# Startup of the fused Mamba, FFN and layernorm kernel: load order and load semaphores, first-chunk projections over two PSUM banks, and the order of prologue work on all five engines

A Trainium2 kernel in raw Bass, reviewed for correctness before it was run.

## The reference

~~~python
import numpy as np
import jax
import jax.numpy as jnp
def _softmax(x, axis=-1):
    return jax.nn.softmax(x, axis=axis)
def _gelu(x):
    return jax.nn.gelu(x, approximate=True)
def _silu(x):
    return jax.nn.silu(x)
def _sigmoid(x):
    return jax.nn.sigmoid(x)
def _layernorm(x, axis=-1, eps=1e-05):
    m = jnp.mean(x, axis=axis, keepdims=True)
    v = jnp.var(x, axis=axis, keepdims=True)
    return (x - m) / jnp.sqrt(v + eps)
def _scatter_add(tgt, idx, src, axis=0):
    return tgt.at[idx].add(src)
def _segment_sum(src, seg, n):
    return jax.ops.segment_sum(src, seg, n)
kernel_name = 'mk_seq_postln_d1_jaxref_r4_10acc4'
def setup_inputs(seed: int=0):
    np.random.seed(seed)
    _w = jnp.asarray
    def _L0_attn_setup():
        import jax, jax.numpy as jnp
        import numpy as np
        D_MODEL = 256
        D_STATE = 16
        D_CONV = 4
        EXPAND = 2
        D_INNER = EXPAND * D_MODEL
        DT_RANK = D_MODEL // 16
        BATCH = 4
        SEQ = 512
        key = jax.random.key(seed)
        ks = jax.random.split(key, 9)
        s = lambda k, shape, sc: jax.random.normal(k, shape, jnp.float32) * sc
        x = s(ks[0], (BATCH, SEQ, D_MODEL), 1.0)
        W_in = s(ks[1], (2 * D_INNER, D_MODEL), D_MODEL ** (-0.5))
        conv_w = s(ks[2], (D_INNER, D_CONV), D_CONV ** (-0.5))
        conv_b = s(ks[3], (D_INNER,), 0.02)
        W_xproj = s(ks[4], (DT_RANK + 2 * D_STATE, D_INNER), D_INNER ** (-0.5))
        W_dt = s(ks[5], (D_INNER, DT_RANK), DT_RANK ** (-0.5))
        b_dt = jax.random.uniform(ks[6], (D_INNER,), jnp.float32, -4.0, -1.0)
        A_log = jnp.log(jnp.tile(jnp.arange(1, D_STATE + 1, dtype=jnp.float32), (D_INNER, 1)))
        D_skip = jnp.ones((D_INNER,), jnp.float32)
        W_out = s(ks[7], (D_MODEL, D_INNER), D_INNER ** (-0.5))
        return dict(x=x, W_in=W_in, conv_w=conv_w, conv_b=conv_b, W_xproj=W_xproj, W_dt=W_dt, b_dt=b_dt, A_log=A_log, D_skip=D_skip, W_out=W_out)
    _L0_attn_in = _L0_attn_setup()
    def _L0_ffn_setup():
        import jax, jax.numpy as jnp
        import numpy as np
        DIM = 256
        HIDDEN = 768
        SCALE = 1.0 / 127.0
        def _dequant(w_int, dtype):
            return w_int.astype(dtype) * jnp.asarray(SCALE, dtype)
        key = jax.random.key(seed)
        k_x, k_g, k_u, k_d = jax.random.split(key, 4)
        x = jax.random.normal(k_x, (4, 512, DIM), dtype=jnp.float32)
        w_gate = jax.random.randint(k_g, (HIDDEN, DIM), -127, 128, dtype=jnp.int32)
        w_up = jax.random.randint(k_u, (HIDDEN, DIM), -127, 128, dtype=jnp.int32)
        w_down = jax.random.randint(k_d, (DIM, HIDDEN), -127, 128, dtype=jnp.int32)
        return {'x': x, 'w_gate': w_gate, 'w_up': w_up, 'w_down': w_down}
    _L0_ffn_in = _L0_ffn_setup()
    _d = {'L0_attn_x': _L0_attn_in['x'], 'L0_attn_W_in': _L0_attn_in['W_in'], 'L0_attn_conv_w': _L0_attn_in['conv_w'], 'L0_attn_conv_b': _L0_attn_in['conv_b'], 'L0_attn_W_xproj': _L0_attn_in['W_xproj'], 'L0_attn_W_dt': _L0_attn_in['W_dt'], 'L0_attn_b_dt': _L0_attn_in['b_dt'], 'L0_attn_A_log': _L0_attn_in['A_log'], 'L0_attn_D_skip': _L0_attn_in['D_skip'], 'L0_attn_W_out': _L0_attn_in['W_out'], 'L0_ffn_w_gate': _L0_ffn_in['w_gate'], 'L0_ffn_w_up': _L0_ffn_in['w_up'], 'L0_ffn_w_down': _L0_ffn_in['w_down']}
    _x0 = _d['L0_attn_x']
    _d['L0_attn_x'] = jax.random.normal(jax.random.fold_in(jax.random.key(seed), 1), (8, 1024, 256), dtype=_x0.dtype)
    del _x0
    return _d
def reference(L0_attn_x, L0_attn_W_in, L0_attn_conv_w, L0_attn_conv_b, L0_attn_W_xproj, L0_attn_W_dt, L0_attn_b_dt, L0_attn_A_log, L0_attn_D_skip, L0_attn_W_out, L0_ffn_w_gate, L0_ffn_w_up, L0_ffn_w_down):
    def _L0_attn_ref(x, W_in, conv_w, conv_b, W_xproj, W_dt, b_dt, A_log, D_skip, W_out):
        import jax, jax.numpy as jnp
        import numpy as np
        D_MODEL = 256
        D_STATE = 16
        D_CONV = 4
        EXPAND = 2
        D_INNER = EXPAND * D_MODEL
        DT_RANK = D_MODEL // 16
        BATCH = 4
        SEQ = 512
        silu = jax.nn.silu
        xz = jnp.einsum('bld,ed->ble', x, W_in)
        xi, z = jnp.split(xz, 2, axis=-1)
        K = conv_w.shape[1]
        L = xi.shape[1]
        xpad = jnp.pad(xi, ((0, 0), (K - 1, 0), (0, 0)))
        xc = sum((xpad[:, k:k + L, :] * conv_w[:, k] for k in range(K)))
        u = silu(xc + conv_b)
        dbl = jnp.einsum('blc,ec->ble', u, W_xproj)
        dt = jax.nn.softplus(jnp.einsum('blr,cr->blc', dbl[..., :DT_RANK], W_dt) + b_dt)
        Bs = dbl[..., DT_RANK:DT_RANK + D_STATE]
        Cs = dbl[..., DT_RANK + D_STATE:]
        A = -jnp.exp(A_log)
        def step(h, inp):
            dt_t, B_t, C_t, u_t = inp
            dA = jnp.exp(dt_t[:, :, None] * A)
            h = h * dA + (dt_t * u_t)[:, :, None] * B_t[:, None, :]
            y = jnp.einsum('bcs,bs->bc', h, C_t)
            return (h, y)
        h0 = jnp.zeros((x.shape[0], D_INNER, D_STATE), x.dtype)
        xs = (jnp.swapaxes(dt, 0, 1), jnp.swapaxes(Bs, 0, 1), jnp.swapaxes(Cs, 0, 1), jnp.swapaxes(u, 0, 1))
        _, ys = jax.lax.scan(step, h0, xs)
        y = jnp.swapaxes(ys, 0, 1) + u * D_skip
        y = y * silu(z)
        return jnp.einsum('blc,dc->bld', y, W_out)
    def _L0_ffn_ref(x, w_gate, w_up, w_down):
        import jax, jax.numpy as jnp
        import numpy as np
        DIM = 256
        HIDDEN = 768
        SCALE = 1.0 / 127.0
        def _dequant(w_int, dtype):
            return w_int.astype(dtype) * jnp.asarray(SCALE, dtype)
        wg = _dequant(w_gate, x.dtype)
        wu = _dequant(w_up, x.dtype)
        wd = _dequant(w_down, x.dtype)
        gate = jnp.einsum('bsd,hd->bsh', x, wg)
        up = jnp.einsum('bsd,hd->bsh', x, wu)
        h = jax.nn.silu(gate) * up
        return jnp.einsum('bsh,dh->bsd', h, wd)
    x = L0_attn_x
    x = _layernorm(x + _L0_attn_ref(x, L0_attn_W_in, L0_attn_conv_w, L0_attn_conv_b, L0_attn_W_xproj, L0_attn_W_dt, L0_attn_b_dt, L0_attn_A_log, L0_attn_D_skip, L0_attn_W_out), axis=-1)
    x = _layernorm(x + _L0_ffn_ref(x, L0_ffn_w_gate, L0_ffn_w_up, L0_ffn_w_down), axis=-1)
    return x
_drawn_inputs = setup_inputs
def setup_inputs(seed=0):
    import zlib
    import numpy as np
    out = dict(_drawn_inputs(seed))
    spreads = {'L0_attn_D_skip': (1.0, 0.2)}
    factors = {'L0_attn_conv_b': 4.852}
    for name, (base, spread) in spreads.items():
        noise = np.random.default_rng([zlib.crc32(name.encode()), seed]).standard_normal(out[name].shape)
        drawn = base * np.exp(spread * noise) if base else spread * noise
        out[name] = jnp.asarray(drawn.astype(out[name].dtype))
    for name, factor in factors.items():
        out[name] = (out[name] * factor).astype(out[name].dtype)
    return out
~~~

## The kernel before

This version passed the check below.

Parts that the change does not touch are left out, as marked.

~~~python
from contextlib import ExitStack
import concourse.bass as bass
from concourse import mybir
P = 128
T = 512
TB = T // P
TS = 32
DM = 256
DI = 512
CB = DI // P
N = 16
R = 16
KW = 4
HD = 768
HB = HD // P
DH = DM // P
EPS = 1e-5
QUADS = CB * N // 4
STEPS = CB * N
EXP_LN_SET = "natural_log_exp_and_others"
ALU = mybir.AluOpType
ACT = mybir.ActivationFunctionType
F32 = mybir.dt.float32
I32 = mybir.dt.int32
PE_SIDE = {
# ... lines 26 to 37 left out
ACT_SIDE = {
# ... lines 39 to 47 left out
SILU_QUAD = 4
SILU_ORDER = [
# ... lines 50 to 55 left out
DVE_SIDE = {
# ... lines 57 to 70 left out
class Chunk:
# ... lines 72 to 75 left out
    @property
    def parity(self):
        return self.half % 2
    def count(self, per, i):
        return self.row * (2 * per) + (self.half * per + i)
    def tokens(self):
        return self.row * (2 * T) + self.half * T
def wait(eng, sem, value):
    if not isinstance(value, int) or value > 0:
        eng.wait_ge(sem, value)
def decay_bank(parity, i):
    return (i + parity) % 3
def decay_before(parity, i):
    if i >= 3:
        return i - 3
    bank = decay_bank(parity, i)
    return max(j for j in range(STEPS) if decay_bank(1 - parity, j) == bank) - STEPS
def mamba_ffn(nc, x, xT, W_inT, conv_w, conv_b, W_xT, W_dtT, b_dt, A_log, D_skip, W_outT,
              w_gT, w_uT, w_dT, out):
    ROWS = x.shape[0] // (2 * T)
    bc_dram = nc.dram_tensor("bc_scratch", [2 * N, T], F32, kind="Internal").ap()
    with ExitStack() as ctx:
        def sb(name, shape, dt=F32):
            return ctx.enter_context(nc.sbuf_tensor(name, shape, dt))
        def pb(name):
            return ctx.enter_context(nc.psum_tensor(name, [P, 512], F32))
        def sem(name):
            return ctx.enter_context(nc.semaphore(name))
# ... lines 104 to 120 left out
        spare = sb("spare", [P, 1])
        xt = sb("xt", [P, 2, DH, T])
        res = sb("res", [P, TB, DM])
        xi = sb("xi", [P, 2, KW - 1 + T])
        hist = sb("hist", [P, CB, KW - 1])
        acc = sb("acc", [P, CB, T])
        u = sb("u", [P, 2, CB, T])
        dt = sb("dt", [P, CB, T])
        dtu = sb("dtu", [P, CB, T])
        sz = sb("sz", [P, TB, DI])
        b_all = sb("b_all", [P, N, T])
        c_col = sb("c_col", [P, 4, N])
        diag_c = sb("diag_c", [P, 4, N, TS])
        dbl = sb("dbl", [R + 2 * N, T])
        drive = sb("drive", [P, 4, 2, T])
        h = sb("h", [P, 2, T, 4])
        state = sb("state", [P, STEPS])
        hT = sb("hT", [P, 4, T])
        yg = sb("yg", [P, TB, DI])
        hid = sb("hid", [P, HB, T])
        stats = sb("stats", [P, 2, TB, 6])
        mv = sb("mv", [P, 2, TB, 2])
        var = sb("var", [P, 2, TB])
        rstd = sb("rstd", [P, 2, TB])
        decay = [pb(f"decay{i}") for i in range(3)]
        tp = [pb(f"tp{i}") for i in range(2)]
        yb = pb("yb")
        bx = pb("bx")
        by = pb("by")
        l_w = sem("l_w"); l_xt = [sem("l_xt0"), sem("l_xt1")]; l_res = sem("l_res")
        st_bc = sem("st_bc"); l_c = sem("l_c"); l_b = [sem(f"l_b{g}") for g in range(4)]
        st_out = sem("st_out")
        p_t = sem("p_t"); p_y = sem("p_y"); p_xi = sem("p_xi"); p_z = sem("p_z"); p_x = sem("p_x")
        p_dt = sem("p_dt"); p_gT = sem("p_gT"); p_out = sem("p_out"); p_x1T = sem("p_x1T")
        p_gate = sem("p_gate"); p_up = sem("p_up"); p_down = sem("p_down")
        a_da = sem("a_da"); a_ev = sem("a_ev"); a_xi = sem("a_xi"); a_u = sem("a_u"); a_z = sem("a_z")
        a_sz = sem("a_sz"); a_dbl = sem("a_dbl"); a_e = sem("a_e"); a_ln = sem("a_ln")
        a_gT = sem("a_gT"); a_x1T = sem("a_x1T"); a_th = sem("a_th"); a_set = sem("a_set")
        v_h = sem("v_h"); v_st = sem("v_st"); v_yg = sem("v_yg"); v_conv = sem("v_conv")
        v_xb = sem("v_xb"); v_mn = sem("v_mn"); v_dt = sem("v_dt"); v_dtu = sem("v_dtu")
        v_r1 = sem("v_r1"); v_s1 = sem("v_s1"); v_x1 = sem("v_x1"); v_gs = sem("v_gs")
        v_hid = sem("v_hid"); v_r2 = sem("v_r2"); v_s2 = sem("v_s2"); v_o = sem("v_o")
        v_set = sem("v_set")
        g_set = sem("g_set"); g_dr = sem("g_dr"); g_dc = sem("g_dc")
        g_n = [sem("g_n1"), sem("g_n2")]
        loads = [
            (w_in[:, :, :], W_inT.rearrange("(a p) n -> p a n", p=P)),
            (w_x[:, :, :], W_xT.rearrange("(a p) n -> p a n", p=P)),
            (w_dt[:, :], W_dtT),
            (w_out[:, :, :], W_outT.rearrange("(a p) n -> p a n", p=P)),
            (w_g[:, :, :].bitcast(I32), w_gT.rearrange("(a p) n -> p a n", p=P)),
            (w_u[:, :, :].bitcast(I32), w_uT.rearrange("(a p) n -> p a n", p=P)),
            (w_d[:, :, :].bitcast(I32), w_dT.rearrange("(a p) n -> p a n", p=P)),
            (cw[:, :, :], conv_w.rearrange("(a p) n -> p a n", p=P)),
            (cbias[:, :], conv_b),
            (bdt[:, :], b_dt),
            (dsk[:, :], D_skip),
            (a_neg[:, :, :], A_log.rearrange("(a p) n -> p a n", p=P)),
        ]
        ALL_LOADED = 16 * len(loads)
        SETUP_V = 8
        block = ctx.enter_context(nc.Block())
        @block.sync
        def _(eng):
            def load_xt(k):
                eng.dma_start(xt[:, k.parity, :, :],
                              xT[:, bass.ds(k.tokens(), T)].rearrange("(a p) t -> p a t", p=P))\
                   .then_inc(l_xt[k.parity], 16)
            def spread_bc(k):
                wait(eng, a_dbl, k.count(2, 2))
                eng.dma_start(bc_dram, dbl[R:R + 2 * N, :]).then_inc(st_bc, 16)
                wait(eng, st_bc, k.count(16, 16))
                for n in range(N):
                    g, s = n // 4, n % 4
                    eng.dma_start(c_col[s:P - 3 + s:4, g, :], bc_dram[N + n, :].rearrange("(b t) -> t b", t=TS),
                                  allow_slow_non_contiguous=True).then_inc(l_c, 16)
            def load_b(g):
                src = bc_dram[4 * g:4 * g + 4, :].rearrange("(o n) t -> o n t", o=1)
                eng.dma_start(b_all[:, 4 * g:4 * g + 4, :], src.to_broadcast([P, 4, T]))\
                   .then_inc(l_b[g], 16)
            def store(k):
                wait(eng, v_o, k.count(4, 4))
                eng.dma_start(out[bass.ds(k.tokens(), T), :].rearrange("(a p) d -> p a d", p=P),
                              res[:, :, :]).then_inc(st_out, 16)
            def load_res(k):
                wait(eng, st_out, k.count(16, 0))
                eng.dma_start(res[:, :, :],
                              x[bass.ds(k.tokens(), T), :].rearrange("(a p) d -> p a d", p=P))\
                   .then_inc(l_res, 16)
            def chunk(k, tail, head, more, late=True):
                if late:
                    store(k + -2)
                if tail:
                    load_res(k + -1)
                if head:
                    spread_bc(k + 1)
                if more:
                    if tail:
                        wait(eng, p_up, k.count(6, 0))
                    else:
                        wait(eng, p_z, k.count(4, 4))
                    load_xt(k + 2)
                if head:
                    for g in range(4):
                        wait(eng, g_dr, k.count(32, 24 + 2 * g + 2))
                        load_b(g)
            for dst, src in loads:
                eng.dma_start(dst, src).then_inc(l_w, 16)
            load_xt(Chunk(0, 0))
            load_xt(Chunk(0, 1))
            spread_bc(Chunk(0, 0))
            for g in range(4):
                load_b(g)
            for half in range(2):
                chunk(Chunk(0, half), half == 1, True, True, False)
            with eng.Fori(1, ROWS - 1) as row:
                for half in range(2):
                    chunk(Chunk(row, half), True, True, True)
            for half in range(2):
                chunk(Chunk(ROWS - 1, half), True, half == 0, False)
            kl = Chunk(ROWS - 1, 1)
            store(kl + -1)
# ... lines 243 to 246 left out
        def _(eng):
            def drive_unit(k, j):
# ... lines 249 to 252 left out
                if j % 16 == 0:
                    wait(eng, v_dtu, k.count(2, j // 16 + 1))
                src = dtu[:, cb, :].rearrange("p (o t) -> p o t", o=1).to_broadcast([P, 2, T])
                nc.gpsimd.tensor_tensor(drive[:, j % 4, :, :], src, b_all[:, n:n + 2, :],
                                        ALU.mult).then_inc(g_dr, 1)
            def diagonals(k, g):
                if g == 0:
                    wait(eng, l_c, k.count(16 * N, 16 * N))
                wait(eng, p_y, k.count(64, -64 + 4 * (12 + g) + 4))
                mask = of_token[:, :].rearrange("p (o t) -> p o t", o=1).to_broadcast([P, N, TS])
                col = c_col[:, g, :].rearrange("p (b o) -> p b o", o=1).to_broadcast([P, N, TS])
                nc.gpsimd.tensor_tensor(diag_c[:, g, :, :], mask, col, ALU.mult).then_inc(g_dc, 1)
            def inverse_std(k, norm):
                wait(eng, (v_s1, v_s2)[norm], k.count(8, 8))
                nc.gpsimd.tensor_tensor(var[:, norm, :], mv[:, norm, :, 1], eps[:, :], ALU.add)\
                  .then_inc(g_n[norm], 1)
                eng.wait_ge(g_n[norm], k.count(2, 1))
                nc.gpsimd.tensor_tensor(rstd[:, norm, :], var[:, norm, :], half_neg[:, :], ALU.pow)\
                  .then_inc(g_n[norm], 1)
            def chunk(k, tail, head, late=True):
                for q in range(QUADS):
                    drive_unit(k, 2 * q)
                    drive_unit(k, 2 * q + 1)
                    if q == 1 and late:
                        inverse_std(k + -2, 1)
                    if q == 4 and tail:
                        inverse_std(k + -1, 0)
                    if q in (0, 1):
                        diagonals(k, q + 2)
                    if q in (14, 15) and head:
                        diagonals(k + 1, q - 14)
            nc.gpsimd.memset(ident[:, :], 0.0).then_inc(g_set, 1)
            nc.gpsimd.memset(half_neg[:, :], -0.5).then_inc(g_set, 1)
            nc.gpsimd.memset(eps[:, :], EPS).then_inc(g_set, 1)
            nc.gpsimd.memset(of_token[:, :], 1.0).then_inc(g_set, 1)
            eng.wait_ge(g_set, 4)
            nc.gpsimd.affine_select(out=ident[:, :], in_=ident[:, :], compare_op=ALU.not_equal, fill=1.0,
                                    base=0, pattern=[[-1, P]], channel_multiplier=1).then_inc(g_set, 1)
            eng.wait_ge(g_set, 5)
            for base, sign in ((0, 1), (3, -1)):
                nc.gpsimd.affine_select(out=of_token[:, :], in_=of_token[:, :], compare_op=ALU.is_ge,
                                        fill=0.0, base=base, pattern=[[-4 * sign, TS]],
                                        channel_multiplier=sign).then_inc(g_set, 1)
                eng.wait_ge(g_set, 6 if sign > 0 else 7)
            diagonals(Chunk(0, 0), 0)
            diagonals(Chunk(0, 0), 1)
            for half in range(2):
                chunk(Chunk(0, half), half == 1, True, False)
            with eng.Fori(1, ROWS - 1) as row:
                for half in range(2):
                    chunk(Chunk(row, half), True, True)
            for half in range(2):
                chunk(Chunk(ROWS - 1, half), True, half == 0)
            inverse_std(Chunk(ROWS - 1, 0), 1)
            inverse_std(Chunk(ROWS - 1, 1), 0)
            inverse_std(Chunk(ROWS - 1, 1), 1)
        @block.scalar
        def _(eng):
            act = nc.scalar.activation
            def decay_step(k, i):
                cb, n = i // N, i % N
                wait(eng, v_h, k.count(STEPS, decay_before(k.parity, i) + 1))
                if i % 32 == 0:
                    wait(eng, v_dt, k.count(2, i // 32 + 1))
                act(decay[decay_bank(k.parity, i)][:, :], dt[:, cb, :], ACT.Exp,
                    scale=a_neg[:, cb, n:n + 1]).then_inc(a_da, 1)
            def evacuate(k, g):
                wait(eng, p_t, k.count(64, g + 1))
                wait(eng, p_y, k.count(64, g - 3))
                act(hT[:, g % 4, :], tp[g % 2][:, :], ACT.Copy).then_inc(a_ev, 1)
            def copy_xi(k, cb):
                wait(eng, p_xi, k.count(4, cb + 1))
                if cb >= 2:
                    wait(eng, v_conv, k.count(24, 6 * (cb - 1)))
                else:
                    wait(eng, v_dt, k.count(2, 0))
                act(xi[:, cb % 2, KW - 1:], bx[:, :], ACT.Copy).then_inc(a_xi, 1)
            def copy_z(k, tb):
                wait(eng, p_z, k.count(4, tb + 1))
                wait(eng, v_yg, k.count(4, 0))
                act(sz[:, tb, :], bx[:, :], ACT.Copy).then_inc(a_z, 1)
            def silu_u(k, cb):
                wait(eng, v_conv, k.count(24, 6 * (cb + 1)))
                wait(eng, p_y, k.count(64, -64))
                act(u[:, k.parity, cb, :], acc[:, cb, :], ACT.Silu).then_inc(a_u, 1)
            def silu_z(k, tb):
                eng.wait_ge(a_z, k.count(4, tb + 1))
                act(sz[:, tb, :], sz[:, tb, :], ACT.Silu).then_inc(a_sz, 1)
            def copy_dbl(k):
                wait(eng, p_x, k.count(1, 1))
                wait(eng, st_bc, k.count(16, 0))
                for b in range(2):
                    act(dbl[:, b * T // 2:(b + 1) * T // 2], bx[b * P // 2:b * P // 2 + R + 2 * N, 0:T // 2],
                        ACT.Copy).then_inc(a_dbl, 1)
            def softplus_log(k, half):
                tmp = xi[:, :, 0:T]
                wait(eng, v_mn, k.count(2, half + 1))
                act(tmp, tmp, ACT.Exp).then_inc(a_e, 1)
                eng.wait_ge(a_e, k.count(2, half + 1))
                act(tmp, tmp, ACT.Ln, bias=1.0).then_inc(a_ln, 1)
            def copy_gT(k, cb):
                wait(eng, p_gT, k.count(4, cb + 1))
                act(hid[:, cb, :], by[:, :], ACT.Copy).then_inc(a_gT, 1)
            def copy_x1T(k, dh):
                wait(eng, p_x1T, k.count(2, dh + 1))
                act(xt[:, (k.parity + 1) % 2, dh, :], by[:, :], ACT.Copy).then_inc(a_x1T, 1)
            def tanh_gate(k, m):
                wait(eng, p_gate, k.count(6, m + 1))
                act(hid[:, m, :], bx[:, :], ACT.Tanh, scale=0.5).then_inc(a_th, 1)
            def side(k, q, j, tail, head):
                for what, i in ACT_SIDE.get((q, j), []):
# ... lines 364 to 379 left out
            def decays(k, q, j, head):
# ... lines 381 to 383 left out
                elif head:
                    decay_step(k + 1, i - STEPS)
            def evacuations(k, q, j, first):
                if q >= 1:
                    evacuate(k, 4 * (q - 1) + j)
                elif not first:
                    evacuate(k + -1, 60 + j)
            def silu_quads(k, q, tail, head):
                for step in SILU_ORDER:
# ... lines 393 to 395 left out
                    if what == "hT":
                        evacuations(k, q + i // 4, i % 4, False)
                    if what == "side":
                        side(k, q + i // 4, i % 4, tail, head)
                    if what == "u" and head:
                        silu_u(k + 1, i)
                    if what == "sz":
                        silu_z(k, i)
            def chunk(k, tail, head, first=False):
                q = 0
                while q < QUADS:
                    if q == SILU_QUAD:
                        silu_quads(k, q, tail, head)
                        q += 2
                        continue
                    for j in range(4):
                        decays(k, q, j, head)
                        evacuations(k, q, j, first)
                        side(k, q, j, tail, head)
                    q += 1
            eng.wait_ge(l_w, ALL_LOADED)
            act(a_neg[:, :, :], a_neg[:, :, :], ACT.Exp).then_inc(a_set, 1)
            k0 = Chunk(0, 0)
            for cb in range(CB):
                copy_xi(k0, cb)
            for cb in range(CB):
                silu_u(k0, cb)
            copy_dbl(k0)
            nc.scalar.preload_act_table_set(EXP_LN_SET)
            for half in range(2):
                softplus_log(k0, half)
            eng.wait_ge(v_set, SETUP_V)
            decay_step(k0, 0)
            decay_step(k0, 1)
            for half in range(2):
                chunk(Chunk(0, half), half == 1, True, half == 0)
            with eng.Fori(1, ROWS - 1) as row:
                for half in range(2):
                    chunk(Chunk(row, half), True, True)
            for half in range(2):
                chunk(Chunk(ROWS - 1, half), True, half == 0)
            kl = Chunk(ROWS - 1, 1)
            for g in range(60, 64):
                evacuate(kl, g)
            for cb in range(CB):
                copy_gT(kl, cb)
            for dh in range(DH):
# ... lines 443 to 446 left out
        def _(eng):
            tt, ts, stt = nc.vector.tensor_tensor, nc.vector.tensor_scalar, nc.vector.scalar_tensor_tensor
            def scan(k, i):
                q = i // 4
# ... lines 451 to 455 left out
                start = 0.0
                if k.parity:
                    start = state[:, i:i + 1]
                    if i == 0:
# ... lines 460 to 468 left out
            def gate_y(k, cb):
                wait(eng, p_y, k.count(64, 16 * (cb + 1)))
                if cb == 0:
                    wait(eng, a_sz, k.count(4, 4))
                    wait(eng, p_gT, k.count(4, 0))
                cols = slice(cb * P, (cb + 1) * P)
                tt(yg[:, :, cols], yb[:, :].rearrange("p (a c) -> p a c", c=P), sz[:, :, cols], ALU.mult)\
                    .then_inc(v_yg, 1)
            def conv(k, cb, part):
                s = cb % 2
                done = 6 * cb
                if part == 0:
                    wait(eng, v_conv, k.count(24, done))
                    wait(eng, v_dtu, k.count(2, 0))
                    if k.parity:
                        nc.vector.tensor_copy(xi[:, s, 0:KW - 1], hist[:, cb, :]).then_inc(v_conv, 1)
                    else:
                        nc.vector.memset(xi[:, s, 0:KW - 1], 0.0).then_inc(v_conv, 1)
                    wait(eng, a_xi, k.count(4, cb + 1))
                    wait(eng, a_u, k.count(4, 0))
                    eng.wait_ge(v_conv, k.count(24, done + 1))
                    nc.vector.tensor_copy(hist[:, cb, :], xi[:, s, T:T + KW - 1])\
                      .then_inc(v_conv, 1)
                    ts(acc[:, cb, :], xi[:, s, 3:3 + T], cw[:, cb, 3:4], cbias[:, cb:cb + 1],
                       ALU.mult, ALU.add).then_inc(v_conv, 1)
                    taps = (2,)
                else:
                    taps = (1, 0)
                for tap in taps:
                    eng.wait_ge(v_conv, k.count(24, done + 5 - tap))
                    stt(acc[:, cb, :], xi[:, s, tap:tap + T], cw[:, cb, tap:tap + 1], acc[:, cb, :],
                        ALU.mult, ALU.add).then_inc(v_conv, 1)
            def add_bias(k, cb):
                wait(eng, p_dt, k.count(4, cb + 1))
                if cb == 0:
                    wait(eng, a_u, k.count(4, 4))
                ts(acc[:, cb, :], bx[:, :], bdt[:, cb:cb + 1], None, ALU.add).then_inc(v_xb, 1)
            def clamp(k, half):
                eng.wait_ge(v_xb, k.count(4, 2 * half + 2))
                if half == 1:
                    eng.wait_ge(v_dt, k.count(2, 1))
                else:
                    eng.wait_ge(v_conv, k.count(24, 24))
                ts(xi[:, :, 0:T], acc[:, 2 * half:2 * half + 2, :], 40.0, None, ALU.min).then_inc(v_mn, 1)
            def dt_half(k, half):
                two = slice(2 * half, 2 * half + 2)
                wait(eng, a_ln, k.count(2, half + 1))
                wait(eng, a_da, k.count(STEPS, -STEPS + 32 * (half + 1)))
                tt(dt[:, two, :], acc[:, two, :], xi[:, :, 0:T], ALU.max).then_inc(v_dt, 1)
                eng.wait_ge(v_dt, k.count(2, half + 1))
                wait(eng, a_u, k.count(4, 4))
                wait(eng, g_dr, k.count(32, -32 + 16 * (half + 1)))
                tt(dtu[:, two, :], dt[:, two, :], u[:, k.parity, two, :], ALU.mult).then_inc(v_dtu, 1)
            def add_and_stats(k, tb, norm, ready, bank, done, stat):
                wait(eng, ready, k.count(4, tb + 1))
                if norm == 0 and tb == 0:
                    wait(eng, l_res, k.count(16, 16))
                tt(res[:, tb, :], bank[:, 0:DM], res[:, tb, :], ALU.add).then_inc(done, 1)
                eng.wait_ge(done, k.count(4, tb + 1))
                nc.vector.bn_stats(stats[:, norm, tb, :], res[:, tb, :]).then_inc(stat, 1)
# ... lines 529 to 531 left out
            def normalise(k, norm, done):
                wait(eng, g_n[norm], k.count(2, 2))
                for tb in range(TB):
                    ts(res[:, tb, :], res[:, tb, :], mv[:, norm, tb, 0:1], rstd[:, norm, tb:tb + 1],
                       ALU.subtract, ALU.mult).then_inc(done, 1)
            def gate_silu(k, m):
                wait(eng, a_th, k.count(6, m + 1))
                stt(hid[:, m, :], hid[:, m, :], 1.0, bx[:, :], ALU.add, ALU.mult).then_inc(v_gs, 1)
            def hidden(k, m):
                wait(eng, p_up, k.count(6, m + 1))
                eng.wait_ge(v_gs, k.count(6, m + 1))
                tt(hid[:, m, :], by[:, :], hid[:, m, :], ALU.mult).then_inc(v_hid, 1)
            def side(k, q, j, tail, head, first, late):
                for what, i, *part in DVE_SIDE.get((q, j), []):
                    if what == "dt_half":
# ... lines 547 to 550 left out
                    if what == "conv" and head:
                        conv(k + 1, i, part[0])
                    if what == "gate_y":
                        if i < 3:
                            gate_y(k, i)
                        elif not first:
                            gate_y(k + -1, 3)
                    if what == "xb" and head:
                        add_bias(k + 1, i)
                    if what == "min" and head:
                        clamp(k + 1, i)
                    if what == "r1" and tail:
                        add_and_stats(k + -1, i, 0, p_out, by, v_r1, v_s1)
                    if what == "norm1" and tail:
                        normalise(k + -1, 0, v_x1)
# ... lines 566 to 569 left out
                    if what == "r2" and tail:
                        add_and_stats(k + -1, i, 1, p_down, (by, bx)[i % 2], v_r2, v_s2)
                    if what == "norm2" and late:
                        normalise(k + -2, 1, v_o)
            def chunk(k, tail, head, first=False, late=True):
                for q in range(QUADS):
                    for j in range(4):
                        scan(k, 4 * q + j)
                        side(k, q, j, tail, head, first, late)
                    if not k.parity:
                        save_state(k, q)
            eng.wait_ge(l_w, ALL_LOADED)
            for w, s in ((w_g, 1.0 / 127.0), (w_u, 1.0 / 127.0)):
                ts(w[:, :, :], w[:, :, :].bitcast(I32), s, None, ALU.mult).then_inc(v_set, 1)
            ts(w_d[:, :, :], w_d[:, :, :].bitcast(I32), 1.0 / 127.0, 0.5, ALU.mult, ALU.mult)\
                .then_inc(v_set, 1)
            eng.wait_ge(g_set, 5)
            for cb in range(CB):
                ts(diag_d[:, cb, :], ident[:, :], dsk[:, cb:cb + 1], None, ALU.mult).then_inc(v_set, 1)
            eng.wait_ge(a_set, 1)
            ts(a_neg[:, :, :], a_neg[:, :, :], -1.0, None, ALU.mult).then_inc(v_set, 1)
            k0 = Chunk(0, 0)
            for cb in range(CB):
                conv(k0, cb, 0)
                conv(k0, cb, 1)
            for cb in range(CB):
                add_bias(k0, cb)
            clamp(k0, 0)
            dt_half(k0, 0)
            clamp(k0, 1)
            for half in range(2):
                chunk(Chunk(0, half), half == 1, True, half == 0, False)
            with eng.Fori(1, ROWS - 1) as row:
                for half in range(2):
                    chunk(Chunk(row, half), True, True)
            for half in range(2):
                chunk(Chunk(ROWS - 1, half), True, half == 0)
            kl = Chunk(ROWS - 1, 1)
            normalise(kl + -1, 1, v_o)
            gate_y(kl, 3)
            for tb in range(TB):
                add_and_stats(kl, tb, 0, p_out, by, v_r1, v_s1)
            normalise(kl, 0, v_x1)
            for m in range(HB):
                gate_silu(kl, m)
                hidden(kl, m)
            for tb in range(TB):
                add_and_stats(kl, tb, 1, p_down, (by, bx)[tb % 2], v_r2, v_s2)
            normalise(kl, 1, v_o)
        @block.tensor
        def _(eng):
# ... lines 621 to 631 left out
            def skip_term(k, cb):
                wait(eng, v_yg, k.count(4, cb))
                wait(eng, a_u, k.count(4, 4))
                for tb in range(TB):
                    mm(yb[:, tb * P:(tb + 1) * P], u[:, k.parity, cb, tb * P:(tb + 1) * P],
                       diag_d[:, cb, :], start=tb == 0, stop=False, skip_group_check=True)
            def sum_states(k, g):
                q, f = g // 4, g % 4
# ... lines 640 to 644 left out
                for b in range(4):
                    last = mm(yb[b * TS:(b + 1) * TS, f * P:(f + 1) * P], diag_c[:, q % 4, 4 * f + b, :],
                              hT[:, g % 4, b * P:(b + 1) * P], start=False, stop=q % 4 == 3,
                              skip_group_check=True)
                last.then_inc(p_y, 1)
            def product(bank, pairs, done):
                for i, (lhsT, rhs) in enumerate(pairs):
                    last = mm(bank, lhsT, rhs, start=i == 0, stop=i == len(pairs) - 1)
                last.then_inc(done, 1)
            def in_xi(k, cb, tail_before):
                if cb == 0:
                    wait(eng, l_xt[k.parity], k.row * 16 + (k.half // 2 + 1) * 16)
                    if tail_before:
                        wait(eng, v_r2, k.count(4, -8))
                    else:
                        wait(eng, v_xb, k.count(4, 0))
                else:
                    wait(eng, a_xi, k.count(4, cb))
                product(bx[:, :], [(w_in[:, d, cb * P:(cb + 1) * P], xt[:, k.parity, d, :])
                                   for d in range(DH)], p_xi)
            def in_z(k, tb, head):
                if tb == 0 and head:
                    wait(eng, a_xi, k.count(4, 8))
                if tb == 0 and not head:
                    wait(eng, v_r2, k.count(4, -4))
                if tb > 0:
                    wait(eng, a_z, k.count(4, tb))
                product(bx[:, :], [(xt[:, k.parity, d, tb * P:(tb + 1) * P], w_in[:, d, DI:2 * DI])
                                   for d in range(DH)], p_z)
            def x_proj(k, z_before):
                wait(eng, a_z, z_before)
                wait(eng, a_xi, k.count(4, 4))
                wait(eng, a_u, k.count(4, 4))
                for c in range(CB):
                    for b in range(2):
                        last = mm(bx[b * P // 2:b * P // 2 + R + 2 * N, 0:T // 2], w_x[:, c, :],
                                  u[:, k.parity, c, b * T // 2:(b + 1) * T // 2],
                                  start=c == 0, stop=c == CB - 1)
                last.then_inc(p_x, 1)
            def dt_proj(k, cb):
                if cb == 0:
                    wait(eng, a_dbl, k.count(2, 2))
                else:
                    wait(eng, v_xb, k.count(4, cb))
                product(bx[:, :], [(w_dt[:, cb * P:(cb + 1) * P], dbl[0:R, :])], p_dt)
            def turn_gated(k, cb):
                wait(eng, v_yg, k.count(4, cb + 1))
                if cb == 0:
                    wait(eng, v_r2, k.count(4, -1))
                else:
                    wait(eng, a_gT, k.count(4, cb))
                for tb in range(TB):
                    last = nc.tensor.transpose(by[:, tb * P:(tb + 1) * P],
                                               yg[:, tb, cb * P:(cb + 1) * P], ident[:, :])
                last.then_inc(p_gT, 1)
            def out_proj(k, tb):
                if tb == 0:
                    wait(eng, a_gT, k.count(4, 4))
                else:
                    wait(eng, v_r1, k.count(4, tb))
                product(by[:, 0:DM], [(hid[:, c, tb * P:(tb + 1) * P], w_out[:, c, :])
                                      for c in range(CB)], p_out)
            def turn_x1(k, dh):
                if dh == 0:
                    wait(eng, v_x1, k.count(4, 4))
                else:
                    wait(eng, a_x1T, k.count(2, 1))
                for tb in range(TB):
                    last = nc.tensor.transpose(by[:, tb * P:(tb + 1) * P],
                                               res[:, tb, dh * P:(dh + 1) * P], ident[:, :])
                last.then_inc(p_x1T, 1)
            def gate_up(k, m, weight, bank, done):
                x1 = xt[:, (k.parity + 1) % 2, :, :]
                product(bank[:, :], [(weight[:, d, m * P:(m + 1) * P], x1[:, d, :])
                                     for d in range(DH)], done)
            def gate(k, m, before):
# ... lines 721 to 732 left out
            def down(k, tb):
# ... lines 734 to 737 left out
                product((by, bx)[tb % 2][:, 0:DM], [(hid[:, m, tb * P:(tb + 1) * P], w_d[:, m, :])
                                                    for m in range(HB)], p_down)
            def side(k, q, j, tail, head, tail_before):
                for what, i in PE_SIDE.get((q, j), []):
                    if what == "xi" and head:
# ... lines 743 to 745 left out
                    if what == "xproj" and head:
                        x_proj(k + 1, k.count(4, 4))
                    if what == "dt" and head:
                        dt_proj(k + 1, i)
                    if what == "gT" and tail:
                        turn_gated(k + -1, i)
# ... lines 752 to 755 left out
                    if what == "gate" and tail:
                        gate(k + -1, i, (v_xb, (k + 1).count(4, 4)) if head else (a_z, k.count(4, 4)))
                    if what == "up" and tail:
                        up(k + -1, i)
                    if what == "down" and tail:
                        down(k + -1, i)
            def chunk(k, tail, head, first=False, second=False):
                for q in range(QUADS):
                    for j in range(4):
                        g = 4 * (q - 1) + j
                        if g >= 0:
                            transposes(k, g)
                        elif not first:
                            transposes(k + -1, 64 + g)
                        side(k, q, j, tail, head, not (first or second))
                        if g >= 1:
                            sum_states(k, g - 1)
                        elif not first:
                            sum_states(k + -1, 63 + g)
            eng.wait_ge(l_w, ALL_LOADED)
            eng.wait_ge(g_set, 5)
            eng.wait_ge(v_set, SETUP_V)
            k0 = Chunk(0, 0)
            for cb in range(CB):
                in_xi(k0, cb, False)
            x_proj(k0, 0)
            for cb in range(CB):
                dt_proj(k0, cb)
            for half in range(2):
                chunk(Chunk(0, half), half == 1, True, half == 0, half == 1)
            with eng.Fori(1, ROWS - 1) as row:
                for half in range(2):
                    chunk(Chunk(row, half), True, True)
            for half in range(2):
                chunk(Chunk(ROWS - 1, half), True, half == 0)
            kl = Chunk(ROWS - 1, 1)
            for g in range(60, 64):
                transposes(kl, g)
                sum_states(kl, g - 1)
            sum_states(kl, 63)
            for cb in range(CB):
                turn_gated(kl, cb)
            for tb in range(TB):
# ... lines 799 to 806 left out
def kernel(L0_attn_x, L0_attn_W_in, L0_attn_conv_w, L0_attn_conv_b, L0_attn_W_xproj, L0_attn_W_dt,
# ... lines 808 to 823 left out
    args = [nc.dram_tensor(k, v.shape, mybir.dt.from_np(v.dtype), kind="ExternalInput").ap()
            for k, v in arrays.items()]
    out = nc.dram_tensor("out", x.shape, F32, kind="ExternalOutput").ap()
# ... lines 827 to 830 left out
~~~

## The change

The prologue should begin computing as soon as the first token chunk, half of `w_in` and the convolution weights have arrived, instead of waiting for every weight. The loads are split over `l_in`, `l_cv` and `l_w`, and the first chunk's `in_xi` and `dt_proj` alternate between `bx` and `by` so that TensorE overlaps the evacuations. The B broadcasts are issued before the C columns, the first drive units before the first diagonals, and the first decays before the second softplus half. The steady-state loop keeps its schedule through default arguments.

~~~diff
--- before.py
+++ after.py
@@ -146,9 +146,9 @@
         tp = [pb(f"tp{i}") for i in range(2)]
         yb = pb("yb")
         bx = pb("bx")
         by = pb("by")
-        l_w = sem("l_w"); l_xt = [sem("l_xt0"), sem("l_xt1")]; l_res = sem("l_res")
+        l_in = sem("l_in"); l_cv = sem("l_cv"); l_w = sem("l_w"); l_xt = [sem("l_xt0"), sem("l_xt1")]; l_res = sem("l_res")
         st_bc = sem("st_bc"); l_c = sem("l_c"); l_b = [sem(f"l_b{g}") for g in range(4)]
         st_out = sem("st_out")
         p_t = sem("p_t"); p_y = sem("p_y"); p_xi = sem("p_xi"); p_z = sem("p_z"); p_x = sem("p_x")
         p_dt = sem("p_dt"); p_gT = sem("p_gT"); p_out = sem("p_out"); p_x1T = sem("p_x1T")
@@ -162,35 +162,39 @@
         v_hid = sem("v_hid"); v_r2 = sem("v_r2"); v_s2 = sem("v_s2"); v_o = sem("v_o")
         v_set = sem("v_set")
         g_set = sem("g_set"); g_dr = sem("g_dr"); g_dc = sem("g_dc")
         g_n = [sem("g_n1"), sem("g_n2")]
+        conv_loads = [
+            (cw[:, :, :], conv_w.rearrange("(a p) n -> p a n", p=P)),
+            (cbias[:, :], conv_b),
+        ]
         loads = [
-            (w_in[:, :, :], W_inT.rearrange("(a p) n -> p a n", p=P)),
             (w_x[:, :, :], W_xT.rearrange("(a p) n -> p a n", p=P)),
             (w_dt[:, :], W_dtT),
+            (bdt[:, :], b_dt),
+            (a_neg[:, :, :], A_log.rearrange("(a p) n -> p a n", p=P)),
+            (dsk[:, :], D_skip),
             (w_out[:, :, :], W_outT.rearrange("(a p) n -> p a n", p=P)),
             (w_g[:, :, :].bitcast(I32), w_gT.rearrange("(a p) n -> p a n", p=P)),
             (w_u[:, :, :].bitcast(I32), w_uT.rearrange("(a p) n -> p a n", p=P)),
             (w_d[:, :, :].bitcast(I32), w_dT.rearrange("(a p) n -> p a n", p=P)),
-            (cw[:, :, :], conv_w.rearrange("(a p) n -> p a n", p=P)),
-            (cbias[:, :], conv_b),
-            (bdt[:, :], b_dt),
-            (dsk[:, :], D_skip),
-            (a_neg[:, :, :], A_log.rearrange("(a p) n -> p a n", p=P)),
         ]
-        ALL_LOADED = 16 * len(loads)
+        ALL_LOADED = 16 * (1 + len(loads))
         SETUP_V = 8
         block = ctx.enter_context(nc.Block())
         @block.sync
         def _(eng):
             def load_xt(k):
                 eng.dma_start(xt[:, k.parity, :, :],
                               xT[:, bass.ds(k.tokens(), T)].rearrange("(a p) t -> p a t", p=P))\
                    .then_inc(l_xt[k.parity], 16)
-            def spread_bc(k):
+            def spread_bc(k, b_first=False):
                 wait(eng, a_dbl, k.count(2, 2))
                 eng.dma_start(bc_dram, dbl[R:R + 2 * N, :]).then_inc(st_bc, 16)
                 wait(eng, st_bc, k.count(16, 16))
+                if b_first:
+                    for g in range(4):
+                        load_b(g)
                 for n in range(N):
                     g, s = n // 4, n % 4
                     eng.dma_start(c_col[s:P - 3 + s:4, g, :], bc_dram[N + n, :].rearrange("(b t) -> t b", t=TS),
                                   allow_slow_non_contiguous=True).then_inc(l_c, 16)
@@ -223,15 +227,19 @@
                 if head:
                     for g in range(4):
                         wait(eng, g_dr, k.count(32, 24 + 2 * g + 2))
                         load_b(g)
+            load_xt(Chunk(0, 0))
+            for half in (slice(0, DI), slice(DI, 2 * DI)):
+                eng.dma_start(w_in[:, :, half], W_inT[:, half].rearrange("(a p) n -> p a n", p=P))\
+                   .then_inc(l_in if half.start == 0 else l_w, 16)
+                if half.start == 0:
+                    for dst, src in conv_loads:
+                        eng.dma_start(dst, src).then_inc(l_cv, 16)
             for dst, src in loads:
                 eng.dma_start(dst, src).then_inc(l_w, 16)
-            load_xt(Chunk(0, 0))
             load_xt(Chunk(0, 1))
-            spread_bc(Chunk(0, 0))
-            for g in range(4):
-                load_b(g)
+            spread_bc(Chunk(0, 0), b_first=True)
             for half in range(2):
                 chunk(Chunk(0, half), half == 1, True, True, False)
             with eng.Fori(1, ROWS - 1) as row:
                 for half in range(2):
@@ -268,12 +276,15 @@
                   .then_inc(g_n[norm], 1)
                 eng.wait_ge(g_n[norm], k.count(2, 1))
                 nc.gpsimd.tensor_tensor(rstd[:, norm, :], var[:, norm, :], half_neg[:, :], ALU.pow)\
                   .then_inc(g_n[norm], 1)
-            def chunk(k, tail, head, late=True):
+            def chunk(k, tail, head, late=True, first=False):
                 for q in range(QUADS):
                     drive_unit(k, 2 * q)
                     drive_unit(k, 2 * q + 1)
+                    if q == 0 and first:
+                        diagonals(k, 0)
+                        diagonals(k, 1)
                     if q == 1 and late:
                         inverse_std(k + -2, 1)
                     if q == 4 and tail:
                         inverse_std(k + -1, 0)
@@ -293,12 +304,10 @@
                 nc.gpsimd.affine_select(out=of_token[:, :], in_=of_token[:, :], compare_op=ALU.is_ge,
                                         fill=0.0, base=base, pattern=[[-4 * sign, TS]],
                                         channel_multiplier=sign).then_inc(g_set, 1)
                 eng.wait_ge(g_set, 6 if sign > 0 else 7)
-            diagonals(Chunk(0, 0), 0)
-            diagonals(Chunk(0, 0), 1)
-            for half in range(2):
-                chunk(Chunk(0, half), half == 1, True, False)
+            for half in range(2):
+                chunk(Chunk(0, half), half == 1, True, False, half == 0)
             with eng.Fori(1, ROWS - 1) as row:
                 for half in range(2):
                     chunk(Chunk(row, half), True, True)
             for half in range(2):
@@ -319,15 +328,15 @@
             def evacuate(k, g):
                 wait(eng, p_t, k.count(64, g + 1))
                 wait(eng, p_y, k.count(64, g - 3))
                 act(hT[:, g % 4, :], tp[g % 2][:, :], ACT.Copy).then_inc(a_ev, 1)
-            def copy_xi(k, cb):
+            def copy_xi(k, cb, bank=bx):
                 wait(eng, p_xi, k.count(4, cb + 1))
                 if cb >= 2:
                     wait(eng, v_conv, k.count(24, 6 * (cb - 1)))
                 else:
                     wait(eng, v_dt, k.count(2, 0))
-                act(xi[:, cb % 2, KW - 1:], bx[:, :], ACT.Copy).then_inc(a_xi, 1)
+                act(xi[:, cb % 2, KW - 1:], bank[:, :], ACT.Copy).then_inc(a_xi, 1)
             def copy_z(k, tb):
                 wait(eng, p_z, k.count(4, tb + 1))
                 wait(eng, v_yg, k.count(4, 0))
                 act(sz[:, tb, :], bx[:, :], ACT.Copy).then_inc(a_z, 1)
@@ -412,22 +421,22 @@
                         decays(k, q, j, head)
                         evacuations(k, q, j, first)
                         side(k, q, j, tail, head)
                     q += 1
-            eng.wait_ge(l_w, ALL_LOADED)
-            act(a_neg[:, :, :], a_neg[:, :, :], ACT.Exp).then_inc(a_set, 1)
             k0 = Chunk(0, 0)
             for cb in range(CB):
-                copy_xi(k0, cb)
+                copy_xi(k0, cb, (bx, by)[cb % 2])
             for cb in range(CB):
                 silu_u(k0, cb)
             copy_dbl(k0)
             nc.scalar.preload_act_table_set(EXP_LN_SET)
-            for half in range(2):
-                softplus_log(k0, half)
+            eng.wait_ge(l_w, ALL_LOADED)
+            act(a_neg[:, :, :], a_neg[:, :, :], ACT.Exp).then_inc(a_set, 1)
+            softplus_log(k0, 0)
             eng.wait_ge(v_set, SETUP_V)
             decay_step(k0, 0)
             decay_step(k0, 1)
+            softplus_log(k0, 1)
             for half in range(2):
                 chunk(Chunk(0, half), half == 1, True, half == 0)
             with eng.Fori(1, ROWS - 1) as row:
                 for half in range(2):
@@ -497,13 +506,13 @@
                 for tap in taps:
                     eng.wait_ge(v_conv, k.count(24, done + 5 - tap))
                     stt(acc[:, cb, :], xi[:, s, tap:tap + T], cw[:, cb, tap:tap + 1], acc[:, cb, :],
                         ALU.mult, ALU.add).then_inc(v_conv, 1)
-            def add_bias(k, cb):
+            def add_bias(k, cb, bank=bx):
                 wait(eng, p_dt, k.count(4, cb + 1))
                 if cb == 0:
                     wait(eng, a_u, k.count(4, 4))
-                ts(acc[:, cb, :], bx[:, :], bdt[:, cb:cb + 1], None, ALU.add).then_inc(v_xb, 1)
+                ts(acc[:, cb, :], bank[:, :], bdt[:, cb:cb + 1], None, ALU.add).then_inc(v_xb, 1)
             def clamp(k, half):
                 eng.wait_ge(v_xb, k.count(4, 2 * half + 2))
                 if half == 1:
                     eng.wait_ge(v_dt, k.count(2, 1))
@@ -577,8 +586,13 @@
                         scan(k, 4 * q + j)
                         side(k, q, j, tail, head, first, late)
                     if not k.parity:
                         save_state(k, q)
+            k0 = Chunk(0, 0)
+            eng.wait_ge(l_cv, 16 * len(conv_loads))
+            for cb in range(CB):
+                conv(k0, cb, 0)
+                conv(k0, cb, 1)
             eng.wait_ge(l_w, ALL_LOADED)
             for w, s in ((w_g, 1.0 / 127.0), (w_u, 1.0 / 127.0)):
                 ts(w[:, :, :], w[:, :, :].bitcast(I32), s, None, ALU.mult).then_inc(v_set, 1)
             ts(w_d[:, :, :], w_d[:, :, :].bitcast(I32), 1.0 / 127.0, 0.5, ALU.mult, ALU.mult)\
@@ -587,14 +601,10 @@
             for cb in range(CB):
                 ts(diag_d[:, cb, :], ident[:, :], dsk[:, cb:cb + 1], None, ALU.mult).then_inc(v_set, 1)
             eng.wait_ge(a_set, 1)
             ts(a_neg[:, :, :], a_neg[:, :, :], -1.0, None, ALU.mult).then_inc(v_set, 1)
-            k0 = Chunk(0, 0)
             for cb in range(CB):
-                conv(k0, cb, 0)
-                conv(k0, cb, 1)
-            for cb in range(CB):
-                add_bias(k0, cb)
+                add_bias(k0, cb, (bx, by)[cb % 2])
             clamp(k0, 0)
             dt_half(k0, 0)
             clamp(k0, 1)
             for half in range(2):
@@ -650,18 +660,18 @@
             def product(bank, pairs, done):
                 for i, (lhsT, rhs) in enumerate(pairs):
                     last = mm(bank, lhsT, rhs, start=i == 0, stop=i == len(pairs) - 1)
                 last.then_inc(done, 1)
-            def in_xi(k, cb, tail_before):
-                if cb == 0:
+            def in_xi(k, cb, tail_before, banks=(bx,)):
+                if cb < len(banks):
                     wait(eng, l_xt[k.parity], k.row * 16 + (k.half // 2 + 1) * 16)
                     if tail_before:
                         wait(eng, v_r2, k.count(4, -8))
                     else:
                         wait(eng, v_xb, k.count(4, 0))
                 else:
-                    wait(eng, a_xi, k.count(4, cb))
-                product(bx[:, :], [(w_in[:, d, cb * P:(cb + 1) * P], xt[:, k.parity, d, :])
+                    wait(eng, a_xi, k.count(4, cb - len(banks) + 1))
+                product(banks[cb % len(banks)][:, :], [(w_in[:, d, cb * P:(cb + 1) * P], xt[:, k.parity, d, :])
                                    for d in range(DH)], p_xi)
             def in_z(k, tb, head):
                 if tb == 0 and head:
                     wait(eng, a_xi, k.count(4, 8))
@@ -680,14 +690,14 @@
                         last = mm(bx[b * P // 2:b * P // 2 + R + 2 * N, 0:T // 2], w_x[:, c, :],
                                   u[:, k.parity, c, b * T // 2:(b + 1) * T // 2],
                                   start=c == 0, stop=c == CB - 1)
                 last.then_inc(p_x, 1)
-            def dt_proj(k, cb):
-                if cb == 0:
+            def dt_proj(k, cb, banks=(bx,)):
+                if cb < len(banks):
                     wait(eng, a_dbl, k.count(2, 2))
                 else:
-                    wait(eng, v_xb, k.count(4, cb))
-                product(bx[:, :], [(w_dt[:, cb * P:(cb + 1) * P], dbl[0:R, :])], p_dt)
+                    wait(eng, v_xb, k.count(4, cb - len(banks) + 1))
+                product(banks[cb % len(banks)][:, :], [(w_dt[:, cb * P:(cb + 1) * P], dbl[0:R, :])], p_dt)
             def turn_gated(k, cb):
                 wait(eng, v_yg, k.count(4, cb + 1))
                 if cb == 0:
                     wait(eng, v_r2, k.count(4, -1))
@@ -771,17 +781,18 @@
                         if g >= 1:
                             sum_states(k, g - 1)
                         elif not first:
                             sum_states(k + -1, 63 + g)
+            eng.wait_ge(l_in, 16)
+            k0 = Chunk(0, 0)
+            for cb in range(CB):
+                in_xi(k0, cb, False, (bx, by))
             eng.wait_ge(l_w, ALL_LOADED)
+            x_proj(k0, 0)
+            for cb in range(CB):
+                dt_proj(k0, cb, (bx, by))
             eng.wait_ge(g_set, 5)
             eng.wait_ge(v_set, SETUP_V)
-            k0 = Chunk(0, 0)
-            for cb in range(CB):
-                in_xi(k0, cb, False)
-            x_proj(k0, 0)
-            for cb in range(CB):
-                dt_proj(k0, cb)
             for half in range(2):
                 chunk(Chunk(0, half), half == 1, True, half == 0, half == 1)
             with eng.Fori(1, ROWS - 1) as row:
                 for half in range(2):
~~~

## The check

The check is the build for the chip, then a run in the instruction-level simulator with its race detector on. The run must end, and the outputs must be finite and agree with the reference within bounds. The ways it can end:

A. it passes
B. a data race: two accesses to the same memory (SBUF, PSUM or DRAM) that nothing orders, a PSUM bank conflict among them
C. a semaphore race: a wait that different increments can meet, or an increment or clear that is not ordered with a wait and can change what the wait sees
D. deadlock or hang: instructions wait on each other for ever, whether the build finds the cycle, the simulator stops, or the run times out
E. NaN or inf turns up in an output or on the way
F. wrong values: finite, but they differ from the reference by more than the check allows
G. a read of memory that was never written or still holds another tile's data, or an access out of bounds
H. the build refuses the kernel: no space, an operand or instruction that the hardware rules do not allow, or a check of the builder such as low-precision accumulation
I. the chip stops the program with an error

## The review, before the run

**Load semaphores.**
- `l_in` gets one DMA, and TensorE waits for 16.
- `l_cv` gets two DMAs, and VectorE waits for `16 * len(conv_loads)` = 32.
- `l_w` gets the second half of `w_in` plus nine loads. That is 160, equal to `16 * (1 + len(loads))`.
- No wait sits at a partial count of a shared semaphore.

Before its `l_w` wait, TensorE reads only `w_in` columns 0:512 and `xt[:, 0]`, covered by `l_in` and `l_xt[0]`. Of the loaded tensors, VectorE reads only `cw` and `cbias`. ScalarE reads only PSUM and `acc`. The readers of `w_x`, `w_dt`, `bdt`, `a_neg` and `dsk` all come after a wait for 160.

**`w_in` halves.** The second-half DMA can be in flight while TensorE reads the first half. The columns are disjoint but interleaved over the two `d` blocks. The old code already let `gate_y(kl, 3)` write strided `yg[:, :, cols]` beside `turn_gated(kl, 0)`, with nothing ordering the two. So interleaved disjoint accesses passed the detector.

**Banks `bx` and `by` in `in_xi`.** cb 0 and 1 start on fresh banks. cb 2 rewrites `bx` after `a_xi` ≥ 1, and cb 3 rewrites `by` after `a_xi` ≥ 2. Each count is exactly the copy that read that bank. `x_proj` waits for `a_xi` ≥ 4, so both banks are drained.

**Banks in `dt_proj`.**
- cb 0 (`bx`) waits for `a_dbl` ≥ 2.
- cb 1 (`by`) is covered by the earlier `a_xi` ≥ 4.
- cb 2 and 3 wait for `v_xb` ≥ 1 and ≥ 2, the matching `add_bias` reads.

**Next use of the banks.** The first `in_xi` for Chunk(0,1) has `tail_before` False and waits for `v_xb` ≥ 4. The first later write of `by` is `turn_gated` in chunk (0,1), after that wait in TensorE order. With `banks=(bx,)` the formulas `cb - len(banks) + 1` and `cb < len(banks)` reduce to the old ones.

**Deadlock.**
- Conv: TensorE `in_xi` → ScalarE `copy_xi` → VectorE `conv`. `copy_xi` 2 and 3 need `v_conv` ≥ 6 and ≥ 12, which need only `a_xi` 1 and 2.
- `silu_u` needs `v_conv` 24. Then come `x_proj`, `copy_dbl` and the `a_neg` Exp (`a_set`).
- VectorE needs `a_set` before `add_bias`. TensorE's `dt_proj` cb 2 needs `v_xb` 1. `copy_dbl` needs only `p_x`, so no cycle closes.
- `v_set` reaches 2+1+4+1 = 8 before `add_bias`. TensorE now waits for it after `dt_proj`, before any use of `diag_d` or the scaled FFN weights.

**Softplus split.** `decay_step(k0, 0)` needs `v_dt` ≥ 1, which comes from `dt_half(k0, 0)` and needs only `a_ln` 1. `clamp(k0, 1)` waits for `v_xb` 4 and `v_dt` 1 and runs before any scan. So `softplus_log(k0, 1)` gets `v_mn` 2. Its reuse of `xi` is ordered by `v_dt` and `v_mn`.

**GpSimd.** Diagonals 0 and 1 now follow drive units 0 and 1, and `g_dc` still counts diagonals 0, 1, 2, 3 in order. Their `p_y` thresholds for Chunk(0,0) are at most 0. Drive needs `l_b` and `v_dtu`, and neither depends on a diagonal. `l_c` is now waited on after two drive units rather than before them, still ahead of drive units 2 and 3 and long before `spread_bc` of chunk 1. This is the place to trust least: the `g_dc` wait in `sum_states` is among the omitted lines, and quad 0 can no longer rely on drive order for its diagonal.

**DRAM scratch.** `load_b` and the column loads all follow the `st_bc` wait. The next overwrite waits for chunk 1's `a_dbl`, which follows the scans and sums of quads 0 to 3 of chunk 0, and these come after both loads.

**Remaining points.**
- `xi[:, s, 0:KW-1]` is still cleared before the taps read it.
- SBUF and PSUM allocation is unchanged, at eight banks.
- Default bank arguments bind after `bx` exists, and `load_b` is defined before `spread_bc` is called.
- The arithmetic is unchanged. The `a_neg` Exp now runs under a set that contains Exp.

A 91%, B 3%, C 2%, D 2%, E 0.3%, F 0.7%, G 0.5%, H 0.4%, I 0.1%.

Forecast: A

## The result

The version passed the check.

## Which parts matter

Each of these was run through the same check:

- the change without its part at lines 654 to 783 (from `def in_xi(k, cb, tail_before):`) of the kernel before: deadlocked ("DeadlockException: Deadlock detected! / simulate(): machine quiescent with 7 timeline(s) still parked — deadlock: /   core 0 I-1029: parked on SemWait { wait: SyncWait { sync_type: semaphore, id: 115, ant_name: Some("p_xi"), wait_mode: sem_ge_imm, wait_value: Some(1), wait_reg: None }, receive_overhead_ns: 8 }")

## Why

**Order of the prologue waits.** This is the riskiest place, and the run with a part left out bears on it. In the passing version TensorE waits for `eng.wait_ge(l_in, 16)`, issues the four `in_xi`, waits for `l_w`, issues `x_proj` and the four `dt_proj`, and only then waits for `eng.wait_ge(v_set, SETUP_V)`.

Without the TensorE part, the other engines keep the new order and TensorE keeps the old one:
- TensorE: the wait for `v_set` ≥ 8 stands before `in_xi(k0, 0)`, whose product raises `p_xi`.
- ScalarE: `copy_xi(k0, 0)` stands first. Its wait for `p_xi` ≥ 1 comes before the copy that raises `a_xi`.
- VectorE: `conv(k0, 0, 0)` stands before every `v_set` increment and waits for `a_xi` ≥ 1.

So TensorE waits for VectorE, VectorE for ScalarE, and ScalarE for TensorE. The run reported a wait on `p_xi` with `wait_value: Some(1)`, which matches the first `copy_xi`. The other parked timelines are not printed, so the other two links are read from the code.

**A second cycle close by (not run).** The `a_neg` Exp now stands after `copy_dbl(k0)` on ScalarE, and VectorE's eighth `v_set` increment follows `eng.wait_ge(a_set, 1)`. `copy_dbl` waits for `p_x`, which `x_proj` raises. Putting TensorE's `v_set` wait between `in_xi` and `x_proj` would therefore also close a cycle. Putting it between `x_proj` and `dt_proj` would not.

**Two banks.** `in_xi` writes `banks[cb % len(banks)]`, and `copy_xi` reads `(bx, by)[cb % 2]`. The wait `k.count(4, cb - len(banks) + 1)` gives 1 for cb 2 and 2 for cb 3, the copies that drained those banks. `dt_proj` and `add_bias` pair the same way over `v_xb`. Dropping the `+ 1` would let cb 2 write `bx` with no wait for the copy of cb 0. Changing the bank on one engine only would pair a write with the wrong read. Neither was run.

**Load counts.** `l_w` receives ten DMAs, which is 160 and equals `16 * (1 + len(loads))`. Had the second half of `w_in` been left out of the count, a wait for 144 could pass with one load unfinished (not run). `l_in` and `l_cv` are awaited at their full 16 and 32.

**Softplus split.** `decay_step(k0, 0)` needs `v_dt` ≥ 1, which follows `softplus_log(k0, 0)` through `dt_half(k0, 0)`. `clamp(k0, 1)` stands before VectorE's first scan, so `softplus_log(k0, 1)` gets `v_mn` ≥ 2 without needing a scan.

**GpSimd.** The first two diagonals moved behind drive units 0 and 1. For Chunk(0,0) their `p_y` thresholds are at most 0, and `g_dc` still counts diagonals 0 to 3 in order.

**What is not settled.** The left-out part holds both the new wait order and TensorE's side of the bank rotation. Its run stopped before any bank could be misused, so it tests only the order. The `g_dc` wait in `sum_states` is not printed. For the new order, the passing run is the only evidence shown for it.

## On a chip

The Trainium skill's page "ScalarE: Activation LUTs" says that a function missing from the active table set gives wrong values without a fault, and that `natural_log_exp_and_others` holds both exp and ln. The moved `a_neg` Exp, which now follows `nc.scalar.preload_act_table_set(EXP_LN_SET)`, therefore relies on a matching set being active. The page adds that a pass of the compiler back end normally puts in the load an activation needs. Nothing shown says whether the simulator models this. Nothing shown measures whether the new start is faster on a chip.

## The review in hindsight

The forecast was right. The step that decided it was tracing the prologue across three engines: `in_xi`, `copy_xi`, `conv`, then `copy_dbl`, `a_set`, `v_set`, `add_bias`. It found no closed cycle. It also computed `l_w` as 160 and matched `a_xi` 1 and 2 to the copies that drained `bx` and `by`.

One weakness is of emphasis. The review named the `g_dc` wait as the place to trust least. The run with the TensorE part left out shows that the prologue hangs when TensorE keeps its old wait order. The review recorded that "TensorE now waits for it after `dt_proj`", but justified that place only by the later uses of `diag_d` and the scaled FFN weights. It did not say that the wait must also stand after `in_xi` and `x_proj`, because VectorE now raises `v_set` only after the convolutions, and its eighth increment waits for `a_set`, which now follows `copy_dbl`.

The argument for the split `w_in` load was an analogy: a VectorE write beside a TensorE read was taken to stand for a DMA write beside a TensorE read. The pass agrees with the conclusion.

## What to carry to other kernels

When prologue work is reordered on one engine, list every wait on the other engines that stands before the work it depends on, and trace the loop of waits again for the mixed order. Here the new order on VectorE and ScalarE deadlocked with the old order on TensorE, so TensorE's order had to move with theirs. When loads are split over several semaphores, wait for the full sum on each, since the Trainium skill's page "DMA: Bandwidth & Descriptors" says an intermediate value does not tell which bytes have landed.
